# A change to a kernel

A Trainium2 kernel in raw Bass. Each change is traced through the code before it is run; then its result is given, and at the end why.

## The inputs

From the reference program:

~~~python
kernel_name = 'mk_seq_preln_d1_jaxref_r8_2a67a3'
~~~

The reference program's inputs, by name, type and shape:

~~~text
L0_attn_x: float32 [1, 2048, 128]
L0_attn_Wq: float32 [128, 128]
L0_attn_bq: float32 [128]
L0_attn_Wk: float32 [128, 128]
L0_attn_bk: float32 [128]
L0_attn_Wv: float32 [128, 128]
L0_attn_bv: float32 [128]
L0_attn_Wo: float32 [128, 128]
L0_attn_bo: float32 [128]
L0_attn_decay_params: float32 [16, 2]
L0_attn_mix_weights: float32 [16, 2]
L0_ffn_Wr: float32 [128, 8]
L0_ffn_br: float32 [8]
L0_ffn_W1: float32 [8, 128, 512]
L0_ffn_b1: float32 [8, 512]
L0_ffn_W2: float32 [8, 512, 128]
L0_ffn_b2: float32 [8, 128]
~~~

## The kernel

This version passes the check below. Parts that the changes do not touch are left out, as marked.

~~~python
from contextlib import ExitStack
import numpy as np
import concourse.bass as bass
from concourse import mybir
ALU = mybir.AluOpType
ACT = mybir.ActivationFunctionType
AX = mybir.AxisListType
F32 = mybir.dt.float32
BF16 = mybir.dt.bfloat16
F16 = mybir.dt.float16
F32R = mybir.dt.float32r
P = 128
S = 2048
E = 128
H, D, N = 16, 8, 2
T = S // P
QB = 512
NB = S // QB
BT = QB // P
X, F = 8, 512
FC = F // P
EPS = 1e-5
TOP_P = 0.8
WIDTHS = (1024, 512, 256, 128)
LV = len(WIDTHS)
V = LV + 1
ROWS = N * D
PAIRS = ((0, 0), (0, 1), (0, 2), (1, 0), (1, 1), (2, 0))
RUNS = ((0, 3), (3, 2), (5, 1))
KR = len(PAIRS) * ROWS
SH = KR + 3
ASLOTS, BSLOTS, PSLOTS = 3, 3, 6
U = 3
STEPS_IN_LOOP = 12
GROUP = 4
LAG = 3
EARLY = 1
AHEAD = 20
BUILD_ORDER = (V - 1,) + tuple(range(LV))
POOL_LINKS = 2 + N
UNITS = T * NB
BUILD_TICKS = (("base", (15,)), ("factor", (17, 21, 23, 25)), ("high", (27, 29, 31, 37, 39)),
               ("middle", (41, 43, 45, 47, 53)), ("powers", (59,)))
MAXIMA_SUMS = 2
def block_pieces(own, other, tile):
    if own != other:
        v = 0 if own // 2 != other // 2 else 1
        return [(v, 0, QB)]
    a = tile % BT
    return [(2, 256 * (1 - a // 2), 256), (3, 128 * (a ^ 1), 128), (V - 1, 128 * a, 128)]
def key_order(block):
    diag = [BT * block + a for a in range(BT)]
    rest = [j for j in range(T) if j // BT != block]
    out = []
    for a in range(BT):
        out += [diag[a]] + rest[3 * a:3 * a + 3]
    return out
def diagonals(n):
    return sum(key_order(u // T)[u % T] // BT == u // T for u in range(n))
def build_program(nc, a, out):
    ctx = ExitStack()
    with ctx:
        def sb(name, shape, dt=F32):
            return ctx.enter_context(nc.sbuf_tensor(name, shape, dt))
        def sem(name):
            return ctx.enter_context(nc.semaphore(name))
        xn = sb("xn", [P, T, E])
        ident = sb("ident", [P, P])
# ... lines 69 to 72 left out
        cols = sb("cols", [P, 8])
        wqk = sb("wqk", [P, H, 2 * ROWS])
# ... lines 75 to 81 left out
        mixt = sb("mixt", [P, H, 1 + N])
        mixh = sb("mixh", [P, 1 + N])
# ... lines 84 to 86 left out
        wst = sb("wst", [P, 2 * ROWS])
        masks = sb("masks", [P, U, P])
        maske = sb("maske", [P, 2, P])
        vals = sb("vals", [P, T, H, D])
        vh = sb("vh", [P, U, T, 32])
# ... lines 92 to 98 left out
        with ExitStack() as attention:
            def attn(name, shape, dt=F32):
                return attention.enter_context(nc.sbuf_tensor(name, shape, dt))
# ... lines 102 to 114 left out
        xL = sb("xL", [P, S], F32R)
# ... lines 116 to 118 left out
        xH = sb("xH", [P, S], F32R)
        SA = [ctx.enter_context(nc.psum_tensor(f"SA{i}", [P, QB], F32)) for i in range(ASLOTS)]
        SB = [ctx.enter_context(nc.psum_tensor(f"SB{i}", [P, QB], F32)) for i in range(BSLOTS)]
        PV = ctx.enter_context(nc.psum_tensor("PV", [P, QB], F32))
        MISC = ctx.enter_context(nc.psum_tensor("MISC", [P, QB], F32))
        in_x = [sem(f"in_x{i}") for i in range(NB)]
        in_c = sem("in_c")
# ... lines 126 to 128 left out
        ones_set = sem("ones_set")
# ... lines 130 to 132 left out
        normed = sem("normed")
        transposed = sem("transposed")
        xT_ready = sem("xT_ready")
        v_made = sem("v_made")
        v_ready = sem("v_ready")
        small = sem("small")
        small_act = sem("small_act")
        tables = sem("tables")
        wst_ready = sem("wst_ready")
        base_made = sem("base_made")
        base_ready = sem("base_ready")
        fac_ready = sem("fac_ready")
        maske_ready = sem("maske_ready")
        xs_ready = sem("xs_ready")
        high_ready = sem("high_ready")
        rest_ready = sem("rest_ready")
        middle_ready = sem("middle_ready")
        pool_chain = sem("pool_chain")
        parts_ready = sem("parts_ready")
        mask_ready = sem("mask_ready")
        staged = [sem(f"staged{s}") for s in range(U)]
        shifted = [sem(f"shifted{s}") for s in range(U)]
        a_made = sem("a_made")
        a_free = sem("a_free")
        a_masked = sem("a_masked")
        b_plain = sem("b_plain")
        b_raw = sem("b_raw")
# ... lines 160 to 162 left out
        pv_used = sem("pv_used")
# ... lines 164 to 171 left out
        x1_in, small_in, w1_in, w2_in = sem("x1_in"), sem("small_in"), sem("w1_in"), sem("w2_in")
        oT_made, oT_ready = sem("oT_made"), sem("oT_ready")
        wo_made, x1_ready = sem("wo_made"), sem("x1_ready")
        x1_biased = sem("x1_biased")
        lg_ready = sem("lg_ready")
        rt_made, rt_step, rt_act = sem("rt_made"), sem("rt_step"), sem("rt_act")
        gT_made, gT_ready = sem("gT_made"), sem("gT_ready")
        g_out = sem("g_out")
        g_in = [sem(f"g_in{i}") for i in range(NB * 2)]
        xL_ready = sem("xL_ready")
        w_rounded, w_split = sem("w_rounded"), sem("w_split")
        up_made = sem("up_made")
        up_out = sem("up_out")
        up_scaled = sem("up_scaled")
        h_high = sem("h_high")
        h_ready = sem("h_ready")
        h_free = sem("h_free")
        y_out, yT_made, y_done, stored = sem("y_out"), sem("yT_made"), sem("y_done"), sem("stored")
        n_consts = 8 * 16
        class Turn:
            def __init__(self, eng, index, value):
                self.eng, self.index, self.value = eng, index, value
        def count_turns(it, per_turn, n):
            if it is None:
                return n
            it.eng.reg_add(it.value, it.index * per_turn, n)
            return it.value
        def count(it, per_head, n):
            return count_turns(it, U * per_head, n)
        def apart(eng):
            eng.sem_inc(passed, 1)
        def head(it, k):
            return k if it is None else it.index * U + k
        def gathered(it, k):
            n = 16 * 2 * len(RUNS) * NB
            return count_turns(it, n, (k // U + 1) * n)
        def shifts(it, k):
            n = 16 * LV * NB
            return count_turns(it, n, (k // U + 1) * n)
        def turns(eng, body):
            value = eng.alloc_register("wait_value")
            with eng.Fori(0, STEPS_IN_LOOP // U) as index:
                body(Turn(eng, index, value), range(U))
            body(None, range(STEPS_IN_LOOP, H))
        def builds(it, k):
            return it is not None or k + U < H
# ... lines 218 to 243 left out
        def widen(ap, n):
            return ap.unsqueeze(2).broadcast_to([P, T, n])
# ... lines 246 to 248 left out
        FW = X * F
        x = f2[:, 0:T * E].rearrange("p (t e) -> p t e", e=E)
        x1 = vals[:].rearrange("p t h d -> p t (h d)")
# ... lines 252 to 259 left out
        wrv = f1[:, o1 + 32:o1 + 40]
# ... lines 261 to 263 left out
        lg = f1[:, o1 + 320:o1 + 448].rearrange("p (t x) -> p t x", x=X)
        gate = f1[:, o1 + 448:o1 + 576].rearrange("p (t x) -> p t x", x=X)
        rt1 = f1[:, o1 + 576:o1 + 592]
        rt2 = f1[:, o1 + 592:o1 + 608]
        cum = f1[:, o1 + 608:o1 + 736].rearrange("p (t x) -> p t x", x=X)
        eq0 = f1[:, o1 + 736:o1 + 864].rearrange("p (t x) -> p t x", x=X)
        oz = 2 * X * QB
        big1 = f0[:, oz:oz + T * X * X].rearrange("p (t a b) -> p t a b", a=X, b=X)
        big2 = f2[:, oz:oz + T * X * X].rearrange("p (t a b) -> p t a b", a=X, b=X)
        gateT = xn[:].rearrange("p t e -> p (t e)")
        free = parts[:].rearrange("p a v q -> p (a v q)").bitcast(F32)
        up = [free[:, 0:QB], free[:, QB:2 * QB], pvs[:, 0, :], pvs[:, 1, :]]
        hH, hL = ([hidden[:, part, i, :] for i in range(4)] for part in range(2))
        yT = probs[:, 2:2 + NB, :]
        block = ctx.enter_context(nc.Block())
        @block.sync
        def _(sp):
            for i in range(NB):
                sp.dma_start(x[:, BT * i:BT * (i + 1), :],
                             a["x"][QB * i:QB * (i + 1), :].rearrange("(t p) e -> p t e", p=P)).then_inc(in_x[i], 16)
            for dst, name in ((cols, "c_cols"), (dec, "dec"), (mixw, "mix"), (bqk, "bqk")):
                sp.dma_start(dst[:], a[name]).then_inc(in_t, 16)
            for dst, name in ((ident, "c_ident"), (wqk, "wqk"), (wv, "wv"), (bvo, "bvo"), (dist, "c_dist"),
                              (absd, "c_absd"), (groups, "c_groups"), (wo, "wo")):
                sp.dma_start(dst[:], a[name]).then_inc(in_c, 16)
            for s in range(U):
                sp.dma_start(stage[s][KR:P, 1], a["c_rest"]).then_inc(in_rest, 16)
            for s in range(U):
                if s == U - 1:
                    sp.wait_ge(normed, T)
                sp.dma_start(stage[s][SH:P, 0], a["c_rest"][SH - KR:]).then_inc(in_rest, 16)
            def gather(it, k):
                s = k % U
                sp.wait_ge(parts_ready, count(it, V, V * (k + 1)))
                for c, n in RUNS:
                    for side in range(2):
                        for i in range(NB):
                            p0 = 2 * ROWS * i + ROWS * side
                            src = parts[p0:p0 + ROWS, 0:n, :, :] if side else \
                                parts[p0:p0 + ROWS, PAIRS[c][0]:PAIRS[c][0] + 1, :, :].broadcast_to([ROWS, n, V, QB])
                            sp.dma_start(stage[s][ROWS * c:ROWS * (c + n), side, i, :, :],
                                         src).then_inc(staged[s], 16)
            def maxima_rows(it, k):
                s = k % U
                sp.wait_ge(nmT_ready, count(it, 1, k + 1))
                apart(sp)
                for i in range(NB):
                    for v in range(LV):
                        sp.dma_start(stage[s][KR:SH, 0, i, v, :], nmT[3 * BT * i:3 * BT * (i + 1), :])\
                            .then_inc(shifted[s], 16)
# ... lines 314 to 316 left out
            def turn(it, heads):
                for k in heads:
                    if it is not None or k + 1 < H:
                        maxima_rows(it, k + 1)
                    sp.wait_ge(exp_done, count(it, UNITS, UNITS * (k + 1) + BSLOTS))
                    apart(sp)
                    if builds(it, k):
                        gather(it, k + U)
                    if it is None and k == H - U:
                        sp.wait_ge(mask_ready, 2 * H)
                        sp.dma_start(x1, a["x"].rearrange("(t p) e -> p t e", p=P)).then_inc(x1_in, 16)
                        for dst, name, s in ((wrv, "wr", small_in), (brv, "br", small_in), (b1v, "b1", small_in),
                                             (b2v, "b2", small_in), (tiev, "c_tie", small_in), (w1, "w1", w1_in),
                                             (w2, "w2", w2_in)):
                            sp.dma_start(dst, a[name]).then_inc(s, 16)
            turns(sp, turn)
            sp.wait_ge(gT_ready, 4)
            sp.dma_start(a["scratch"], gateT[0:X, :]).then_inc(g_out, 16)
            sp.wait_ge(g_out, 16)
            for i in range(NB):
                if i >= 2:
                    sp.wait_ge(up_scaled, X * FC * (i - 1))
                for part, (e0, e1) in enumerate(((0, FIRST_GATES), (FIRST_GATES, X))):
                    sp.dma_start(gates[i][:, e0:e1, :], a["scratch"][e0:e1, QB * i:QB * (i + 1)].unsqueeze(0)
                                 .broadcast_to([P, e1 - e0, QB])).then_inc(g_in[2 * i + part], 16)
            for i in range(NB):
                sp.wait_ge(y_done, i + 1)
                sp.dma_start(out[QB * i:QB * (i + 1), :].rearrange("(t p) e -> p t e", p=P),
                             x1[:, BT * i:BT * (i + 1), :]).then_inc(stored, 16)
            sp.wait_ge(stored, 16 * NB)
        @block.gpsimd
        def _(pool):
            pool.memset(vh[:], 0.0).then_inc(ones_set, 1)
            pool.wait_ge(ones_set, 1)
            pool.memset(vh[:, :, :, D:D + 1], 1.0).then_inc(ones_set, 1)
            pool.sem_inc(o_ready, 1)
            pool.wait_ge(in_c, n_consts)
            pool.wait_ge(tables, 1)
            pool.wait_ge(v_ready, NB)
            def build(it, k):
                hd = head(it, k)
                done = [0]
                def link(ins):
                    done[0] += 1
                    ins.then_inc(pool_chain, 1)
                    pool.wait_ge(pool_chain, count(it, POOL_LINKS, POOL_LINKS * k + done[0]))
                if it is not None or k >= 1:
                    pool.wait_ge(base_made, count(it, 1, k))
                apart(pool)
                pool.tensor_copy(wst[:], wqk[:, bass.ds(hd, 1), :]).then_inc(wst_ready, 1)
                pool.wait_ge(base_ready, count(it, 1, k + 1))
                link(pool.tensor_copy(mixh[:], mixt[:, bass.ds(hd, 1), :]))
                if it is not None or k >= 1:
                    pool.wait_ge(parts_ready, count(it, V, V * k))
                apart(pool)
                pool.tensor_scalar(xs[:, V - 1, :], base[:], cols[:, 2:3], None, ALU.mult).then_inc(xs_ready, 1)
                link(pool.tensor_scalar(base[:], base[:], mixh[:, 0:1], None, ALU.mult))
                for v in range(LV):
                    pool.wait_ge(fac_ready, count(it, LV, LV * k + v + 1))
                    pool.tensor_tensor(xs[:, v, :], xs[:, v, :], base[:], ALU.mult).then_inc(xs_ready, 1)
                for n, v in enumerate(BUILD_ORDER):
                    pool.wait_ge(high_ready, count(it, V, V * k + n + 1))
                    pool.tensor_tensor(xs[:, v], xs[:, v], parts[:, 0, v], ALU.subtract).then_inc(rest_ready, 1)
                for n, v in enumerate(BUILD_ORDER):
                    pool.wait_ge(middle_ready, count(it, V, V * k + n + 1))
                    pool.tensor_tensor(parts[:, 2, v], xs[:, v], parts[:, 1, v], ALU.subtract)\
                        .then_inc(parts_ready, 1)
                pool.wait_ge(maske_ready, count(it, 1, k + 1))
                for n in range(N):
                    apart(pool)
                    link(pool.tensor_scalar(maske[:, n, :], maske[:, n, :], mixh[:, n + 1:n + 2], None, ALU.mult))
                if it is not None or k >= U:
                    pool.wait_ge(pv_used, count(it, UNITS, UNITS * (k - U + 1) + PSLOTS))
                pool.tensor_tensor(masks[:, k % U, :], maske[:, 0, :], maske[:, 1, :], ALU.add).then_inc(mask_ready, 1)
                pool.tensor_copy(vh[:, k % U, :, 0:D], x1[:, :, bass.ds(hd * D, D)]).then_inc(mask_ready, 1)
            for h in range(U):
                build(None, h)
            def output(it, k):
                hd = head(it, k)
                pool.wait_ge(rz_ready, count(it, 1, k + 1))
                pool.tensor_tensor(
                    xn[:, :, bass.ds(hd * D, D)], ou[:, :, 0:D],
                    widen(rz[:], D), ALU.mult).then_inc(o_ready, 1)
            def turn(it, heads):
                for k in heads:
                    if builds(it, k):
                        build(it, k + U)
                    output(it, k)
                    if it is None and k == H - 2:
                        pool.wait_ge(x1_in, 16)
                        pool.tensor_tensor(x1, x1, bvo[:, 1:2, :].broadcast_to([P, T, E]), ALU.add)\
                            .then_inc(x1_biased, 1)
            turns(pool, turn)
            for n, (whole, high, low) in enumerate(((w1, w1h, w1l), (w2, w2h, w2l))):
                pool.wait_ge(w_rounded, n + 1)
                pool.tensor_tensor(low, whole, high.bitcast(F32), ALU.subtract).then_inc(w_split, 1)
            for g in range(NB * X * FC):
                pool.wait_ge(h_high, g + 1)
                pool.tensor_tensor(hL[g % 4], up[g % 4], hH[g % 4].bitcast(F32), ALU.subtract).then_inc(h_ready, 1)
        @block.scalar
        def _(act):
# ... lines 418 to 423 left out
            act.wait_ge(bn_done, 2 * T)
            act.activation(rstd[:], mv[:, :, 1], ACT.Sqrt, bias=cols[:, 4:5]).then_inc(sqrt_done, 1)
            for g in range(NB):
                act.wait_ge(transposed, g + 1)
                act.activation(xT[:, QB * g:QB * (g + 1)], (MISC, PV)[g % 2][:, :], ACT.Copy).then_inc(xT_ready, 1)
            act.wait_ge(tables, 1)
            def build(it, k):
                hd = head(it, k)
                act.wait_ge(base_made, count(it, 1, k + 1))
                if it is not None or k >= 1:
                    act.wait_ge(xs_ready, count(it, V, V * k))
                act.activation(base[:], MISC[:, :], ACT.Identity, bias=bqk[:, bass.ds(hd, 1)],
                               scale=cols[:, 0:1]).then_inc(base_ready, 1)
            def factor(it, k, v):
                if v == 0 and (it is not None or k >= 1):
                    act.wait_ge(parts_ready, count(it, V, V * k))
                act.activation(xs[:, v, :], dist[:, QB * v:QB * (v + 1)], ACT.Exp,
                               scale=dec[:, bass.ds(head(it, k), 1)]).then_inc(fac_ready, 1)
            def high(it, k, v):
                act.wait_ge(xs_ready, count(it, V, V * k + v + 1))
                if v == 0 and (it is not None or k >= 1):
                    act.wait_ge(staged[(k - 1) % U], gathered(it, k - 1))
                act.activation(parts[:, 0, BUILD_ORDER[v], :], xs[:, BUILD_ORDER[v], :], ACT.Copy).then_inc(high_ready, 1)
            def middle(it, k, v):
                act.wait_ge(rest_ready, count(it, V, V * k + v + 1))
                act.activation(parts[:, 1, BUILD_ORDER[v], :], xs[:, BUILD_ORDER[v], :], ACT.Copy)\
                    .then_inc(middle_ready, 1)
            def powers(it, k):
                if it is not None or k >= 1:
                    act.wait_ge(mask_ready, count(it, 2, 2 * k))
                act.activation(maske[:, 0, :], absd[:], ACT.Exp, scale=dec[:, bass.ds(head(it, k) * 2 + H, 1)])
                act.activation(maske[:, 1, :], absd[:], ACT.Exp,
                               scale=dec[:, bass.ds(head(it, k) * 2 + (H + 1), 1)]).then_inc(maske_ready, 1)
            for h in range(U):
                build(None, h)
# ... lines 459 to 465 left out
            def turn(it, heads):
                units = [(k, n) for k in heads for n in range(UNITS)]
                for u in range(0, len(units), GROUP):
                    units[u], units[u + 1] = units[u + 1], units[u]
                for u, (k, n) in enumerate(units):
                    i, r = divmod(n, T)
                    if r % GROUP == 0:
                        act.wait_ge(b_diag, count(it, T, T * k + diagonals(n) + 1))
                    else:
                        act.wait_ge(b_plain, count(it, UNITS - T, (UNITS - T) * k + n - diagonals(n) + 1))
                    if r == LAG + 1 and u > T:
                        evacuate(it, *((k, i - 1) if i else (k - 1, NB - 1)))
                    act.wait_ge(pv_used, count(it, UNITS, k * UNITS + n + 1))
                    act.activation(probs[:, (k * UNITS + n) % PSLOTS, :], SB[(k * UNITS + n) % BSLOTS][:, :],
                                   ACT.Exp).then_inc(exp_done, 1)
                    if builds(it, k):
                        for task, when in BUILD_TICKS:
                            if n in when:
                                tasks = {"base": build, "factor": factor, "high": high, "middle": middle,
                                         "powers": powers}
                                which = (when.index(n),) if len(when) > 1 else ()
                                tasks[task](it, k + U, *which)
                evacuate(it, heads[-1], NB - 1)
            def evacuate(it, k, i):
                act.wait_ge(pv_used, count(it, UNITS, k * UNITS + T * (i + 1) + PSLOTS))
                act.wait_ge(pvs_free, count(it, NB, k * NB + i + 1))
                act.activation(pvs[:, i % 2, :], PV[:, :], ACT.Copy).then_inc(pv_out, 1)
            turns(act, turn)
            for g in range(NB):
                act.wait_ge(oT_made, g + 1)
                act.activation(xT[:, QB * g:QB * (g + 1)], SA[g % 2][:, :], ACT.Copy).then_inc(oT_ready, 1)
            act.wait_ge(w1_in, 16)
            act.activation(w1h, w1, ACT.Copy).then_inc(w_rounded, 1)
            act.wait_ge(bn_done, 4 * T)
            act.activation(rstd[:], mv[:, :, 1], ACT.Sqrt, bias=cols[:, 4:5]).then_inc(sqrt_done, 1)
            for g in range(NB):
                act.wait_ge(transposed, NB + g + 1)
                act.activation(xH[:, QB * g:QB * (g + 1)], SA[g % 2][:, :], ACT.Copy)\
                    .then_inc(xT_ready, 1)
            act.wait_ge(rt_step, 2)
            act.activation(lg[:], lg[:], ACT.Exp).then_inc(rt_act, 1)
            act.wait_ge(w2_in, 16)
            act.activation(w2h, w2, ACT.Copy).then_inc(w_rounded, 1)
            for g in range(NB):
                act.wait_ge(gT_made, g + 1)
                act.activation(gateT[0:X, QB * g:QB * (g + 1)], SB[g % 2][0:X, :], ACT.Copy).then_inc(gT_ready, 1)
            def high_part(g):
                act.wait_ge(up_scaled, g + 1)
                if g >= 4:
                    act.wait_ge(h_free, g - 3)
                act.activation(hH[g % 4], up[g % 4], ACT.Copy).then_inc(h_high, 1)
            def y_copy(i):
                act.wait_ge(h_free, X * FC * (i + 1))
                act.activation(yT[:, i, :], (PV, MISC)[i % 2][:, :], ACT.Copy).then_inc(y_out, 1)
            for g in range(NB * X * FC):
                i, u = divmod(g, X * FC)
                e, c = divmod(u, FC)
                act.wait_ge(up_made, g + 1)
                if g >= 4:
                    act.wait_ge(h_ready, g - 3)
                act.activation(up[g % 4], SA[g % 3][:, :], ACT.Relu, bias=b1v[:, e, c:c + 1]).then_inc(up_out, 1)
                if g >= 1:
                    high_part(g - 1)
# ... lines 529 to 533 left out
        def _(pe):
            pe.sem_inc(pv_used, PSLOTS)
            pe.sem_inc(pvs_free, 2)
            pe.wait_ge(in_c, n_consts)
            for g in range(NB):
                pe.wait_ge(normed, BT * (g + 1))
                if g >= 2:
                    pe.wait_ge(xT_ready, g - 1)
                for t in range(BT):
                    mm = pe.transpose((MISC, PV)[g % 2][:, P * t:P * (t + 1)], xn[:, BT * g + t, :], ident[:])
                mm.then_inc(transposed, 1)
            for g in range(NB):
                pe.wait_ge(xT_ready, g + 1)
                for t in range(BT):
                    c = BT * g + t
                    mm = pe.matmul((SA[0], SA[1], SA[2], SB[0])[g][:, P * t:P * (t + 1)], xT[:, P * c:P * (c + 1)],
                                   wv[:], start=True, stop=True, skip_group_check=True)
                mm.then_inc(v_made, 1)
            def base_product(it, k):
                pe.wait_ge(wst_ready, count(it, 1, k + 1))
                for i in range(NB):
                    mm = pe.matmul(MISC[32 * i:32 * (i + 1), :], wst[:], xT[:, QB * i:QB * (i + 1)],
                                   start=True, stop=True, skip_group_check=True)
                mm.then_inc(base_made, 1)
            pe.wait_ge(xT_ready, NB)
            base_product(None, 0)
            def rows(s, used, side, v, token, n):
                c0 = token % QB
                return stage[s][0:used, side, token // QB, v, c0:c0 + n]
            def a_unit(it, k, n):
                i, b = divmod(n, NB)
                s = k % U
                g = (k * UNITS + n)
                pe.wait_ge(a_free, count(it, UNITS, g + 1))
                bank = SA[g % ASLOTS]
                for v, c0, cn in block_pieces(i // BT, b, i):
                    mm = pe.matmul(bank[:, c0:c0 + cn], rows(s, KR, 0, v, P * i, P),
                                   rows(s, KR, 1, v, QB * b + c0, cn),
                                   start=True, stop=True, skip_group_check=True)
                mm.then_inc(a_made, 1)
            def maxima(it, k):
                pe.wait_ge(nm_step, count(it, 5, 5 * (k + 1)))
                apart(pe)
                pe.transpose(MISC[:, :].bitcast(BF16)[0:3 * T, 0:P], nmp[:].rearrange("p b a t -> p (b a t)"), identb[:])\
                  .then_inc(nmT_made, 1)
# ... lines 579 to 592 left out
            def turn(it, heads):
                for what, k, n in timeline(it, heads):
# ... lines 595 to 609 left out
                    elif what == "shift":
# ... lines 611 to 615 left out
                        pe.matmul(SB[(k * UNITS + n) % BSLOTS][:, c0:c0 + P], stage[s][KR:SH, 1, 0, 0, 0:P],
                                  stage[s][KR:SH, 0, i, 0, c0:c0 + P], start=False, stop=True,
                                  skip_group_check=True).then_inc(b_diag, 1)
                    elif what == "a":
                        m = n + AHEAD
# ... lines 621 to 630 left out
                    elif what == "pv":
                        i, r = divmod(GROUP * n, T)
                        if n == 0:
                            pe.wait_ge(mask_ready, count(it, 2, 2 * (k + 1)))
                        if r == 0:
                            pe.wait_ge(pv_out, count(it, NB, k * NB + i + 1))
                        pe.wait_ge(exp_done, count(it, UNITS, k * UNITS + GROUP * (n + 1) + BSLOTS))
                        for c in range(GROUP):
                            pe.matmul(PV[32 * c:32 * (c + 1), :], vh[:, s, key_order(i)[r + c], :],
                                      probs[:, (k * UNITS + GROUP * n + c) % PSLOTS, :],
                                      start=(r == 0), stop=(r == T - GROUP), skip_group_check=True)\
                                .then_inc(pv_used, 1)
                    elif what == "sum":
                        i, t = divmod(n, BT)
                        if t == 0:
                            pe.wait_ge(pv_out, count(it, NB, k * NB + i + 2))
                            pe.wait_ge(ou_step, count(it, NB, NB * k + i + 1))
                            if i == 0 and builds(it, k):
                                pe.wait_ge(base_ready, count(it, 1, k + U + 1))
                            if i == MAXIMA_SUMS and (it is not None or k + 1 < H):
                                pe.wait_ge(nmT_ready, count(it, 1, k + 2))
                        mm = pe.matmul(MISC[:, (D + 1) * t:(D + 1) * (t + 1)], pvs[:, i % 2, P * t:P * (t + 1)],
                                       groups[:], start=True, stop=True, skip_group_check=True)
                        if t == BT - 1:
                            mm.then_inc(pvs_free, 1)
            turns(pe, turn)
            pe.wait_ge(o_ready, H + 1)
            for g in range(NB):
                if g >= 2:
                    pe.wait_ge(oT_ready, g - 1)
                for t in range(BT):
                    mm = pe.transpose(SA[g % 2][:, P * t:P * (t + 1)], xn[:, BT * g + t, :], ident[:])
                mm.then_inc(oT_made, 1)
            for g in range(NB):
                pe.wait_ge(oT_ready, g + 1)
                if g >= 2:
                    pe.wait_ge(x1_ready, g - 1)
                for t in range(BT):
                    c = BT * g + t
                    mm = pe.matmul(SB[g % 2][:, P * t:P * (t + 1)], xT[:, P * c:P * (c + 1)], wo[:],
                                   start=True, stop=True, skip_group_check=True)
                mm.then_inc(wo_made, 1)
            for g in range(NB):
                pe.wait_ge(normed, T + BT * (g + 1))
                if g >= 2:
                    pe.wait_ge(xL_ready, g - 1)
                for t in range(BT):
                    mm = pe.transpose(SA[g % 2][:, P * t:P * (t + 1)], xn[:, BT * g + t, :], ident[:])
                mm.then_inc(transposed, 1)
            pe.wait_ge(xL_ready, NB)
            pe.wait_ge(small_in, 16 * 5)
            for t in range(T):
                for low, part in enumerate((xH, xL)):
                    mm = pe.matmul(SA[2][:, X * t:X * (t + 1)], part[:, P * t:P * (t + 1)].bitcast(F32), wrv,
                                   start=not low, stop=bool(low), skip_group_check=True)
            mm.then_inc(rt_made, 1)
            pe.wait_ge(rt_step, RT_STEPS)
            for g in range(NB):
                if g >= 2:
                    pe.wait_ge(gT_ready, g - 1)
                for t in range(BT):
                    mm = pe.transpose(SB[g % 2][0:X, P * t:P * (t + 1)], gate[:, BT * g + t, :], ident[:])
                mm.then_inc(gT_made, 1)
            total = NB * X * FC
            def split_product(bank, w_parts, x_parts, start, stop):
                for n, (w, x) in enumerate(((0, 0), (0, 1), (1, 0))):
                    mm = pe.matmul(bank[:, :], w_parts[w], x_parts[x],
                                   start=start and n == 0, stop=stop and n == 2, skip_group_check=True)
                return mm
            def up_product(g):
                i, u = divmod(g, X * FC)
                e, c = divmod(u, FC)
                if g == 0:
                    pe.wait_ge(w_split, 1)
                if g >= 3:
                    pe.wait_ge(up_out, g - 2)
                chunk, block = slice(P * c, P * (c + 1)), slice(QB * i, QB * (i + 1))
                split_product(SA[g % 3], (w1h[:, e, chunk], w1l[:, e, chunk]), (xH[:, block], xL[:, block]),
                              True, True).then_inc(up_made, 1)
            def down_product(g):
                i, u = divmod(g, X * FC)
                e, c = divmod(u, FC)
                bank = (PV, MISC)[i % 2]
                if g == 0:
                    pe.wait_ge(w_split, 2)
                if u == 0:
                    if i >= 2:
                        pe.wait_ge(y_out, i - 1)
                    pe.wait_ge(gT_ready, NB)
                    pe.matmul(bank[:, :], b2v, gateT[0:X, QB * i:QB * (i + 1)], start=True, stop=False,
                              skip_group_check=True)
                pe.wait_ge(h_ready, g + 1)
                split_product(bank, (w2h[:, e, c, :], w2l[:, e, c, :]), (hH[g % 4], hL[g % 4]),
                              False, u == X * FC - 1).then_inc(h_free, 1)
            def y_transposes(i):
                pe.wait_ge(y_out, i + 1)
                if i >= 2:
                    pe.wait_ge(y_done, i - 1)
                for t in range(BT):
                    mm = pe.transpose(SB[i % 2][:, P * t:P * (t + 1)], yT[:, i, P * t:P * (t + 1)], ident[:])
                mm.then_inc(yT_made, 1)
            for g in range(total + DOWN_LAG):
                if g < total:
                    up_product(g)
                if g >= DOWN_LAG:
                    down_product(g - DOWN_LAG)
                    if (g - DOWN_LAG) % (X * FC) == 5 and g > X * FC:
                        y_transposes((g - DOWN_LAG) // (X * FC) - 1)
            y_transposes(NB - 1)
        @block.vector
        def _(dve):
            dve.sem_inc(a_free, ASLOTS)
            dve.sem_inc(ou_step, 1)
            def step_of(s, count, ins):
                count[0] += 1
                ins.then_inc(s, 1)
                dve.wait_ge(s, count[0])
            for g in range(NB):
# ... lines 749 to 768 left out
            def statistics(src, g):
                for t in range(BT * g, BT * (g + 1)):
                    dve.bn_stats(stats[:, t, :], src[:, t, :]).then_inc(bn_done, 1)
            def normalise(src, part):
                dve.wait_ge(bn_done, 2 * T * part + T)
                for t in range(T):
                    dve.bn_aggr(mv[:, t, :], stats[:, t, :]).then_inc(bn_done, 1)
                dve.wait_ge(sqrt_done, part + 1)
                dve.reciprocal(rstd[:], rstd[:]).then_inc(rstd_ready, 1)
                dve.wait_ge(rstd_ready, part + 1)
                for t in range(T):
                    dve.tensor_scalar(xn[:, t, :], src[:, t, :], mv[:, t, 0:1], rstd[:, t:t + 1],
                                      ALU.subtract, ALU.mult).then_inc(normed, 1)
            normalise(x, 0)
            dve.wait_ge(in_c, n_consts)
            dve.tensor_copy(identb[:], ident[:])
            for g in range(NB):
                dve.wait_ge(v_made, g + 1)
                bank = (SA[0], SA[1], SA[2], SB[0])[g]
                for t in range(BT):
                    ins = dve.tensor_tensor(vals[:, BT * g + t, :, :].rearrange("p h d -> p (h d)"),
                                            bank[:, P * t:P * (t + 1)], bvo[:, 0, :], ALU.add)
                ins.then_inc(v_ready, 1)
            def a_max(it, k, n):
                i, b = divmod(n, NB)
                g = k * UNITS + n
                bank = SA[g % ASLOTS]
                dve.wait_ge(a_made, count(it, UNITS, g + 1))
                if b == i // BT:
                    if n == 0:
                        dve.wait_ge(mask_ready, count(it, 2, 2 * (k + 1)))
                    tile = bank[:, P * (i % BT):P * (i % BT + 1)]
                    dve.tensor_tensor(tile, tile, masks[:, k % U, :], ALU.mult).then_inc(a_masked, 1)
                    dve.wait_ge(a_masked, count(it, T, k * T + i + 1))
                dve.tensor_reduce(mx[:, n:n + 1], bank[:, :], AX.X, ALU.max).then_inc(a_free, 1)
            def finish(it, k):
                c = [0]
                def link(ins):
                    c[0] += 1
                    ins.then_inc(nm_step, 1)
                    dve.wait_ge(nm_step, count(it, 5, 5 * k + c[0]))
                dve.wait_ge(a_free, count(it, UNITS, (k + 1) * UNITS + ASLOTS))
# ... lines 811 to 817 left out
            def maxima_out(it, k):
                dve.wait_ge(nmT_made, count(it, 1, k + 1))
                if it is not None or k >= 1:
                    dve.wait_ge(shifted[(k - 1) % U], shifts(it, k - 1))
                dve.tensor_copy(nmT[:], MISC[:, :].bitcast(BF16)[0:3 * T, 0:P]).then_inc(nmT_ready, 1)
            def first_maxima():
                for n in range(UNITS):
                    a_max(None, 0, n)
                finish(None, 0)
                maxima_out(None, 0)
                for n in range(AHEAD):
                    a_max(None, 1, n)
            first_maxima()
            def mask(it, k, n):
                i, r = divmod(n, T)
                j = key_order(i)[r]
                if j // BT != i:
                    return
                c0 = P * (j % BT)
                tile = SB[(k * UNITS + n) % BSLOTS][:, c0:c0 + P]
                dve.wait_ge(b_raw, count(it, T, k * T + diagonals(n) + 1))
                dve.tensor_tensor(tile, tile, masks[:, k % U, :], ALU.mult).then_inc(b_masked, 1)
            def turn(it, heads):
                units = [(k, n) for k in heads for n in range(UNITS)]
                order = timeline(it, heads)
                for u in range(EARLY):
                    mask(it, *units[u])
                for what, k, n in order:
                    if what == "b":
                        u = (k - heads[0]) * UNITS + n + EARLY
                        if u < len(units):
                            mask(it, *units[u])
                    elif what == "a":
                        m = n + AHEAD
                        a_max(it, k + 1 + m // UNITS, m % UNITS)
                        if m == UNITS - 1:
                            finish(it, k + 1)
                    elif what == "maxima":
                        maxima_out(it, k + 1)
                    elif what == "sum" and n % BT == BT - 1:
                        i = n // BT
                        dve.wait_ge(pvs_free, count(it, NB, k * NB + i + 3))
                        if i == 0:
                            dve.wait_ge(o_ready, count(it, 1, k + 1))
                        dve.tensor_copy(ou[:, BT * i:BT * (i + 1), :],
                                        MISC[:, 0:BT * (D + 1)].rearrange("p (t d) -> p t d", t=BT))\
                            .then_inc(ou_step, 1)
                        if i == NB - 1:
                            dve.wait_ge(ou_step, count(it, NB, NB * (k + 1) + 1))
                            dve.reciprocal(rz[:], ou[:, :, D]).then_inc(rz_ready, 1)
# ... lines 868 to 871 left out
                rows = x1[:, BT * g:BT * (g + 1), :]
                dve.tensor_tensor(rows, rows, SB[g % 2][:, :].rearrange("p (t e) -> p t e", e=E), ALU.add)\
                   .then_inc(x1_ready, 1)
                dve.wait_ge(x1_ready, g + 1)
                statistics(x1, g)
            normalise(x1, 1)
            for g in range(NB):
                block = slice(QB * g, QB * (g + 1))
                dve.wait_ge(xT_ready, NB + g + 1)
                dve.tensor_tensor(xL[:, block], SA[g % 2][:, :], xH[:, block].bitcast(F32), ALU.subtract)\
                    .then_inc(xL_ready, 1)
            c = [0]
            def link(ins):
                step_of(rt_step, c, ins)
            dve.wait_ge(rt_made, 1)
            dve.wait_ge(small_in, 16 * 5)
            dve.tensor_tensor(lg[:], SA[2][:, 0:T * X].rearrange("p (t x) -> p t x", x=X),
                              brv.unsqueeze(1).broadcast_to([P, T, X]), ALU.add).then_inc(lg_ready, 1)
            dve.wait_ge(lg_ready, 1)
            link(dve.tensor_reduce(rt1, lg[:], AX.X, ALU.max))
            link(dve.tensor_tensor(lg[:], lg[:], widen(rt1, X), ALU.subtract))
            dve.wait_ge(rt_act, 1)
            link(dve.tensor_reduce(rt1, lg[:], AX.X, ALU.add))
            link(dve.reciprocal(rt2, rt1))
# ... lines 896 to 910 left out
            def add_y(i):
                dve.wait_ge(yT_made, i + 1)
                rows = x1[:, BT * i:BT * (i + 1), :]
                dve.tensor_tensor(rows, rows, SB[i % 2][:, :].rearrange("p (t e) -> p t e", e=E), ALU.add)\
                   .then_inc(y_done, 1)
# ... lines 916 to 928 left out
DOWN_LAG = 4
FIRST_GATES = 2
RT_STEPS = 16
def kernel(**inputs):
# ... lines 933 to 935 left out
    def everywhere(v):
        return np.broadcast_to(v, (P,) + v.shape)
    def qk_rows(q, k):
        q, k = (np.repeat(m.reshape(H, 1, D, -1), N, 1) for m in (q, k))
        return np.stack([q, k], 1).reshape(H, 2 * ROWS, -1)
    wqk = qk_rows(g["attn_Wq"], g["attn_Wk"]).transpose(2, 0, 1)
    bqk = np.tile(qk_rows(g["attn_bq"], g["attn_bk"])[:, :, 0].T, (NB, 1))
    dec = g["attn_decay_params"]
    by_row = np.tile(np.repeat(dec.T, D, 0), (2 * NB, 1))
# ... lines 945 to 948 left out
    cols = np.zeros((P, 8), np.float32)
# ... lines 950 to 956 left out
    arrays = {
# ... lines 958 to 969 left out
        "c_groups": np.tile(np.eye(2 * ROWS, D + 1, dtype=np.float32), (NB, 1)),
# ... lines 971 to 978 left out
    for name, v in arrays.items():
        feed[f"in_{name}"] = np.ascontiguousarray(v)
        aps[name] = nc.dram_tensor(f"in_{name}", v.shape, mybir.dt.from_np(v.dtype), kind="ExternalInput").ap()
    aps["scratch"] = nc.dram_tensor("scratch", (X, S), F32, kind="Internal").ap()
    out = nc.dram_tensor("out", (S, E), F32, kind="ExternalOutput").ap()
# ... lines 984 to 987 left out
~~~

## The check

Each version is built for the chip and then run in the instruction-level simulator with its race detector on. The run must end, and the outputs must be finite and agree with the reference within bounds. A version can fail by a data race, a semaphore race, a deadlock, NaN or inf, wrong values, a read of memory that it has not written, or a refusal by the build. The simulator fills memory that was never written with NaN and refuses most reads of bytes that still belong to an earlier tile.

## Change 1, to the kernel above

~~~diff
--- before.py
+++ after.py
@@ -147,7 +147,7 @@
         high_ready = sem("high_ready")
         rest_ready = sem("rest_ready")
         middle_ready = sem("middle_ready")
-        pool_chain = sem("pool_chain")
+        build_chain = sem("build_chain")
         parts_ready = sem("parts_ready")
         mask_ready = sem("mask_ready")
         staged = [sem(f"staged{s}") for s in range(U)]
@@ -178,6 +178,7 @@
         gT_made, gT_ready = sem("gT_made"), sem("gT_ready")
         g_out = sem("g_out")
         g_in = [sem(f"g_in{i}") for i in range(NB * 2)]
+        x2T_ready = sem("x2T_ready")
         xL_ready = sem("xL_ready")
         w_rounded, w_split = sem("w_rounded"), sem("w_split")
         up_made = sem("up_made")
@@ -270,11 +271,48 @@
         oz = 2 * X * QB
         big1 = f0[:, oz:oz + T * X * X].rearrange("p (t a b) -> p t a b", a=X, b=X)
         big2 = f2[:, oz:oz + T * X * X].rearrange("p (t a b) -> p t a b", a=X, b=X)
+        x2T = xn[:].rearrange("p t e -> p (t e)")
         gateT = xn[:].rearrange("p t e -> p (t e)")
         free = parts[:].rearrange("p a v q -> p (a v q)").bitcast(F32)
         up = [free[:, 0:QB], free[:, QB:2 * QB], pvs[:, 0, :], pvs[:, 1, :]]
         hH, hL = ([hidden[:, part, i, :] for i in range(4)] for part in range(2))
         yT = probs[:, 2:2 + NB, :]
+        def build_vectors(eng, it, k):
+            hd = head(it, k)
+            done = [0]
+            def link(ins):
+                done[0] += 1
+                ins.then_inc(build_chain, 1)
+                eng.wait_ge(build_chain, count(it, POOL_LINKS, POOL_LINKS * k + done[0]))
+            if it is not None or k >= 1:
+                eng.wait_ge(base_made, count(it, 1, k))
+            apart(eng)
+            eng.tensor_copy(wst[:], wqk[:, bass.ds(hd, 1), :]).then_inc(wst_ready, 1)
+            eng.wait_ge(base_ready, count(it, 1, k + 1))
+            link(eng.tensor_copy(mixh[:], mixt[:, bass.ds(hd, 1), :]))
+            if it is not None or k >= 1:
+                eng.wait_ge(parts_ready, count(it, V, V * k))
+            apart(eng)
+            eng.tensor_scalar(xs[:, V - 1, :], base[:], cols[:, 2:3], None, ALU.mult).then_inc(xs_ready, 1)
+            link(eng.tensor_scalar(base[:], base[:], mixh[:, 0:1], None, ALU.mult))
+            for v in range(LV):
+                eng.wait_ge(fac_ready, count(it, LV, LV * k + v + 1))
+                eng.tensor_tensor(xs[:, v, :], xs[:, v, :], base[:], ALU.mult).then_inc(xs_ready, 1)
+            for n, v in enumerate(BUILD_ORDER):
+                eng.wait_ge(high_ready, count(it, V, V * k + n + 1))
+                eng.tensor_tensor(xs[:, v], xs[:, v], parts[:, 0, v], ALU.subtract).then_inc(rest_ready, 1)
+            for n, v in enumerate(BUILD_ORDER):
+                eng.wait_ge(middle_ready, count(it, V, V * k + n + 1))
+                eng.tensor_tensor(parts[:, 2, v], xs[:, v], parts[:, 1, v], ALU.subtract)\
+                    .then_inc(parts_ready, 1)
+            eng.wait_ge(maske_ready, count(it, 1, k + 1))
+            for n in range(N):
+                apart(eng)
+                link(eng.tensor_scalar(maske[:, n, :], maske[:, n, :], mixh[:, n + 1:n + 2], None, ALU.mult))
+            if it is not None or k >= U:
+                eng.wait_ge(pv_used, count(it, UNITS, UNITS * (k - U + 1) + PSLOTS))
+            eng.tensor_tensor(masks[:, k % U, :], maske[:, 0, :], maske[:, 1, :], ALU.add).then_inc(mask_ready, 1)
+            eng.tensor_copy(vh[:, k % U, :, 0:D], x1[:, :, bass.ds(hd * D, D)]).then_inc(mask_ready, 1)
         block = ctx.enter_context(nc.Block())
         @block.sync
         def _(sp):
@@ -350,47 +388,9 @@
             pool.wait_ge(ones_set, 1)
             pool.memset(vh[:, :, :, D:D + 1], 1.0).then_inc(ones_set, 1)
             pool.sem_inc(o_ready, 1)
-            pool.wait_ge(in_c, n_consts)
-            pool.wait_ge(tables, 1)
-            pool.wait_ge(v_ready, NB)
-            def build(it, k):
-                hd = head(it, k)
-                done = [0]
-                def link(ins):
-                    done[0] += 1
-                    ins.then_inc(pool_chain, 1)
-                    pool.wait_ge(pool_chain, count(it, POOL_LINKS, POOL_LINKS * k + done[0]))
-                if it is not None or k >= 1:
-                    pool.wait_ge(base_made, count(it, 1, k))
-                apart(pool)
-                pool.tensor_copy(wst[:], wqk[:, bass.ds(hd, 1), :]).then_inc(wst_ready, 1)
-                pool.wait_ge(base_ready, count(it, 1, k + 1))
-                link(pool.tensor_copy(mixh[:], mixt[:, bass.ds(hd, 1), :]))
-                if it is not None or k >= 1:
-                    pool.wait_ge(parts_ready, count(it, V, V * k))
-                apart(pool)
-                pool.tensor_scalar(xs[:, V - 1, :], base[:], cols[:, 2:3], None, ALU.mult).then_inc(xs_ready, 1)
-                link(pool.tensor_scalar(base[:], base[:], mixh[:, 0:1], None, ALU.mult))
-                for v in range(LV):
-                    pool.wait_ge(fac_ready, count(it, LV, LV * k + v + 1))
-                    pool.tensor_tensor(xs[:, v, :], xs[:, v, :], base[:], ALU.mult).then_inc(xs_ready, 1)
-                for n, v in enumerate(BUILD_ORDER):
-                    pool.wait_ge(high_ready, count(it, V, V * k + n + 1))
-                    pool.tensor_tensor(xs[:, v], xs[:, v], parts[:, 0, v], ALU.subtract).then_inc(rest_ready, 1)
-                for n, v in enumerate(BUILD_ORDER):
-                    pool.wait_ge(middle_ready, count(it, V, V * k + n + 1))
-                    pool.tensor_tensor(parts[:, 2, v], xs[:, v], parts[:, 1, v], ALU.subtract)\
-                        .then_inc(parts_ready, 1)
-                pool.wait_ge(maske_ready, count(it, 1, k + 1))
-                for n in range(N):
-                    apart(pool)
-                    link(pool.tensor_scalar(maske[:, n, :], maske[:, n, :], mixh[:, n + 1:n + 2], None, ALU.mult))
-                if it is not None or k >= U:
-                    pool.wait_ge(pv_used, count(it, UNITS, UNITS * (k - U + 1) + PSLOTS))
-                pool.tensor_tensor(masks[:, k % U, :], maske[:, 0, :], maske[:, 1, :], ALU.add).then_inc(mask_ready, 1)
-                pool.tensor_copy(vh[:, k % U, :, 0:D], x1[:, :, bass.ds(hd * D, D)]).then_inc(mask_ready, 1)
-            for h in range(U):
-                build(None, h)
+            pool.wait_ge(mask_ready, 2)
+            for h in range(1, U):
+                build_vectors(pool, None, h)
             def output(it, k):
                 hd = head(it, k)
                 pool.wait_ge(rz_ready, count(it, 1, k + 1))
@@ -400,7 +400,7 @@
             def turn(it, heads):
                 for k in heads:
                     if builds(it, k):
-                        build(it, k + U)
+                        build_vectors(pool, it, k + U)
                     output(it, k)
                     if it is None and k == H - 2:
                         pool.wait_ge(x1_in, 16)
@@ -500,8 +500,10 @@
             act.activation(rstd[:], mv[:, :, 1], ACT.Sqrt, bias=cols[:, 4:5]).then_inc(sqrt_done, 1)
             for g in range(NB):
                 act.wait_ge(transposed, NB + g + 1)
-                act.activation(xH[:, QB * g:QB * (g + 1)], SA[g % 2][:, :], ACT.Copy)\
-                    .then_inc(xT_ready, 1)
+                block = slice(QB * g, QB * (g + 1))
+                act.activation(x2T[:, block], SA[g % 2][:, :], ACT.Copy).then_inc(x2T_ready, 1)
+                act.wait_ge(x2T_ready, g + 1)
+                act.activation(xH[:, block], x2T[:, block], ACT.Copy).then_inc(xT_ready, 1)
             act.wait_ge(rt_step, 2)
             act.activation(lg[:], lg[:], ACT.Exp).then_inc(rt_act, 1)
             act.wait_ge(w2_in, 16)
@@ -670,28 +672,12 @@
                     mm = pe.matmul(SB[g % 2][:, P * t:P * (t + 1)], xT[:, P * c:P * (c + 1)], wo[:],
                                    start=True, stop=True, skip_group_check=True)
                 mm.then_inc(wo_made, 1)
-            for g in range(NB):
-                pe.wait_ge(normed, T + BT * (g + 1))
-                if g >= 2:
-                    pe.wait_ge(xL_ready, g - 1)
-                for t in range(BT):
-                    mm = pe.transpose(SA[g % 2][:, P * t:P * (t + 1)], xn[:, BT * g + t, :], ident[:])
-                mm.then_inc(transposed, 1)
-            pe.wait_ge(xL_ready, NB)
-            pe.wait_ge(small_in, 16 * 5)
-            for t in range(T):
-                for low, part in enumerate((xH, xL)):
-                    mm = pe.matmul(SA[2][:, X * t:X * (t + 1)], part[:, P * t:P * (t + 1)].bitcast(F32), wrv,
-                                   start=not low, stop=bool(low), skip_group_check=True)
-            mm.then_inc(rt_made, 1)
-            pe.wait_ge(rt_step, RT_STEPS)
-            for g in range(NB):
-                if g >= 2:
-                    pe.wait_ge(gT_ready, g - 1)
-                for t in range(BT):
-                    mm = pe.transpose(SB[g % 2][0:X, P * t:P * (t + 1)], gate[:, BT * g + t, :], ident[:])
-                mm.then_inc(gT_made, 1)
-            total = NB * X * FC
+            def router_product(g):
+                pe.wait_ge(x2T_ready, g + 1)
+                pe.wait_ge(small_in, 16 * 5)
+                for t in range(BT * g, BT * (g + 1)):
+                    pe.matmul(SA[2][:, X * t:X * (t + 1)], x2T[:, P * t:P * (t + 1)], wrv,
+                              start=True, stop=True, skip_group_check=True).then_inc(rt_made, 1)
             def split_product(bank, w_parts, x_parts, start, stop):
                 for n, (w, x) in enumerate(((0, 0), (0, 1), (1, 0))):
                     mm = pe.matmul(bank[:, :], w_parts[w], x_parts[x],
@@ -707,6 +693,27 @@
                 chunk, block = slice(P * c, P * (c + 1)), slice(QB * i, QB * (i + 1))
                 split_product(SA[g % 3], (w1h[:, e, chunk], w1l[:, e, chunk]), (xH[:, block], xL[:, block]),
                               True, True).then_inc(up_made, 1)
+            for g in range(NB):
+                pe.wait_ge(normed, T + BT * (g + 1))
+                if g >= 2:
+                    pe.wait_ge(x2T_ready, g - 1)
+                for t in range(BT):
+                    mm = pe.transpose(SA[g % 2][:, P * t:P * (t + 1)], xn[:, BT * g + t, :], ident[:])
+                mm.then_inc(transposed, 1)
+                if g >= 1:
+                    router_product(g - 1)
+            router_product(NB - 1)
+            pe.wait_ge(xL_ready, NB)
+            up_product(0)
+            up_product(1)
+            pe.wait_ge(rt_step, RT_STEPS)
+            for g in range(NB):
+                if g >= 2:
+                    pe.wait_ge(gT_ready, g - 1)
+                for t in range(BT):
+                    mm = pe.transpose(SB[g % 2][0:X, P * t:P * (t + 1)], gate[:, BT * g + t, :], ident[:])
+                mm.then_inc(gT_made, 1)
+            total = NB * X * FC
             def down_product(g):
                 i, u = divmod(g, X * FC)
                 e, c = divmod(u, FC)
@@ -730,7 +737,7 @@
                     mm = pe.transpose(SB[i % 2][:, P * t:P * (t + 1)], yT[:, i, P * t:P * (t + 1)], ident[:])
                 mm.then_inc(yT_made, 1)
             for g in range(total + DOWN_LAG):
-                if g < total:
+                if 2 <= g < total:
                     up_product(g)
                 if g >= DOWN_LAG:
                     down_product(g - DOWN_LAG)
@@ -789,6 +796,9 @@
                     ins = dve.tensor_tensor(vals[:, BT * g + t, :, :].rearrange("p h d -> p (h d)"),
                                             bank[:, P * t:P * (t + 1)], bvo[:, 0, :], ALU.add)
                 ins.then_inc(v_ready, 1)
+            dve.wait_ge(v_ready, NB)
+            dve.wait_ge(ones_set, 2)
+            build_vectors(dve, None, 0)
             def a_max(it, k, n):
                 i, b = divmod(n, NB)
                 g = k * UNITS + n
@@ -878,12 +888,12 @@
             for g in range(NB):
                 block = slice(QB * g, QB * (g + 1))
                 dve.wait_ge(xT_ready, NB + g + 1)
-                dve.tensor_tensor(xL[:, block], SA[g % 2][:, :], xH[:, block].bitcast(F32), ALU.subtract)\
+                dve.tensor_tensor(xL[:, block], x2T[:, block], xH[:, block].bitcast(F32), ALU.subtract)\
                     .then_inc(xL_ready, 1)
             c = [0]
             def link(ins):
                 step_of(rt_step, c, ins)
-            dve.wait_ge(rt_made, 1)
+            dve.wait_ge(rt_made, T)
             dve.wait_ge(small_in, 16 * 5)
             dve.tensor_tensor(lg[:], SA[2][:, 0:T * X].rearrange("p (t x) -> p t x", x=X),
                               brv.unsqueeze(1).broadcast_to([P, T, X]), ALU.add).then_inc(lg_ready, 1)
~~~

### Trace

1. Diff, in order.
   - `pool_chain` is renamed `build_chain`; semaphore `x2T_ready` is added; `x2T` views `xn` flat, as `gateT` does.
   - The Pool's `build` becomes the shared `build_vectors(eng, it, k)`.
   - Pool loses waits `in_c`, `tables` and `v_ready`, gains `mask_ready >= 2`, and builds heads 1 and 2 first.
   - ACT copies `SA[g % 2]` to `x2T`, waits `x2T_ready`, then makes `xH` from `x2T`.
   - PE: router products run per block from `x2T` into `SA[2]`, one `rt_made` each; the `SA` reuse wait becomes `x2T_ready`; `up_product(0)` and `(1)` move before `rt_step`; the main loop skips them.
   - DVE waits `v_ready` and `ones_set`, builds head 0, takes `xL` from `x2T`, and waits `rt_made >= T`.

2. Chain arithmetic. For k=0 `link` runs for the `mixh` copy, the `base` scale and two `maske` scales: 4 = `POOL_LINKS` = 2 + N. DVE waits 1 to 4. Pool at k=1 waits 5 to 8, at k=2 waits 9 to 12. Looped heads reach Pool with its own `Turn` register. The totals equal the old ones.

3. Can Pool increments meet a DVE wait, now that both raise `wst_ready`, `xs_ready`, `rest_ready`, `parts_ready`, `mask_ready` and `build_chain`? Pool's first shared increment comes after `pool.wait_ge(mask_ready, 2)`. Before that only DVE raises `mask_ready`: once for `masks`, once for `vh`. Value 2 needs both, and they are DVE's last two instructions of the build. The Trainium skill states that VectorE's queue is strict FIFO. Pool at k=1 also waits `base_made >= 1` and `parts_ready >= 5`. SP's gather of head 0 at 5, ACT's `powers` of head 1 at 2 and PE at `wst_ready` 1 can be met only by DVE's increments. The two producers are separated in time.

4. Inputs of DVE's build. `wst` reads `wqk`, and `dve.wait_ge(in_c, n_consts)` stands earlier on DVE. `mixt` belongs to the tables, and DVE has no `tables` wait of its own. Is its read ordered? The `mixh` copy follows `base_ready >= 1`; ACT's `build(None, 0)` comes after `act.wait_ge(tables, 1)`, so the order carries through ACT even where DVE itself produced the tables. `vals` is read after `v_ready >= 4`. `vh` is written after `ones_set >= 2`, past both Pool memsets.

5. Same-engine read after write on DVE, where the Trainium skill warns that the drain does not protect.
   - `base` scaled, then used in `xs[:, v] * base`: `link` waits for completion.
   - `xs[:, 4]` written with the first `xs_ready`, then reduced by `parts[:, 0, 4]`: DVE waits `high_ready` 1, which ACT gives after `xs_ready` 1; `BUILD_ORDER[0]` is 4, so the indices match.
   - Rest to low part: `middle_ready` follows ACT's `rest_ready` wait.
   - `mixh` and `maske` go through `link`; `masks` is read by `a_max` after `mask_ready >= 2`.
   - The unscaled `base` read comes just before the in-place `base` scale: a read followed by a write with no wait between, the same pair as in the Pool's old `build`.

   Every true dependency has its wait.

6. Removed Pool waits. `in_c`, `tables` and `v_ready` are covered transitively: DVE waited for `in_c` and `v_ready` and, through `base_ready`, follows `tables`, all before `mask_ready` reaches 2. Pool's rewrite of `wst`, `xs`, `mixh` and `maske` for k=1 follows DVE's use by the same wait. Operands are SBUF with `[P, 1]` scalars of fp32 data; the narrow `parts` output is in SBUF, so the PSUM write rule does not apply.

7. Can startup deadlock? DVE needs `base_ready` 1, so ACT needs `base_made` 1, so PE needs `wst_ready` 1 (DVE, already issued) and `xT_ready` 4. DVE needs nothing from its own `a_max`. If left-out ACT or PE lines put head 1 work between, head 1's `wst` already followed head 0's `mask_ready` on the Pool, so that dependency is old. `a_max` at n=0 waited for `mask_ready` 2 before too. The left-out startup loops cannot gain a cycle from this move. `passed` gets DVE increments; no printed line waits on it.

8. `x2T` over `xn`: does ACT overwrite tiles still needed? Block 0 is tiles 0 to 3, written after `transposed >= 5`, raised by the transpose of tile 3; matmuls complete in program order. DVE may still be normalising tiles 4 to 15, which are disjoint. Block 2 covers tiles 8 to 11, after `transposed` 7; block 3 covers 12 to 15, after 8. The second ACT copy waits `x2T_ready >= g + 1`. DVE waits `xT_ready >= 4 + g + 1`, raised after both copies.

9. `gateT` shares the same bytes, rows 0 to 7. Its first write waits `gT_made` 1, after `rt_step >= 16`, after `rt_made >= 16`, after every router read; DVE's `xL` reads precede the router steps and PE waited `xL_ready` 4. ACT's own `xH` reads reached DVE through `xT_ready`. No reader remains.

10. PSUM. Transposes for g=2 rewrite `SA[0]` after `x2T_ready >= 1`; g=3 rewrites `SA[1]` after 2. Only ACT reads these now, since `xL` uses `x2T`. Router products write 8 columns each, t=0 at 0..7, t=15 at 120..127 of `SA[2]`, each a complete group, so clearing bits costs nothing. `rt_made` counts 4 × 4 = 16 = T. fp32 `x2T` against fp32 `wrv` is a matched pair with K=128.

11. Early up products. `up_product(0)` writes `SA[0]`, `(1)` writes `SA[1]`, after `xL_ready` 4, hence after ACT's last copies. `up_product(2)` takes `SA[2]` without a wait of its own, but stands after `rt_step >= 16`, past DVE's read into `lg`. `up_product(3)` waits `up_out` 1. `w_split` 1 needs Pool after ACT's `w_rounded` 1, which precedes the ACT transposes. `2 <= g < total` leaves each product once, so `up_made` still reaches 128. ACT reaches the up loop later without needing a third product.

12. Router order: PE issues transposes of block 1 before `router_product(0)` waits `x2T_ready` 1, and ACT needs only `transposed` 5. The last, `router_product(3)`, waits 4. `block` in ACT is a local slice; the decorators use the outer name. `total` is set before its loop. Values: `xH + xL` still reconstruct fp32 data, and the router takes the unsplit value.

13. Weighing: no step ends in a failure. The riskiest new access is DVE's read of `mixt` and its sharing of build semaphores with Pool; `eng.wait_ge(base_ready, ...)` behind ACT's `tables` wait closes the first, and `pool.wait_ge(mask_ready, 2)` closes the second. The remainder is left-out lines touching `tables`, `passed` or `rt_made`. The forecast is a pass.

Verdict before the run: it passes the check (chance of passing: 88 in 100).

### Result

The version passed the check.

## Why change 1 passed

A near version failed with a data race:

~~~text
PsumBankConflict: PSUM bank conflict (core 0): DVE READ(SA0) and the earlier Activation READ(SA0) both use PSUM bank 0, partitions 0-31, and nothing orders them: the earlier instruction is Activation instruction #1375 and engine DVE is only synchronized with Activation instructions through #1374.
Prior Instruction I-3410 : ACT Activation out=[dt.float32@xn_set:[[2048, 128], [1, 512]]] in=[dt.float32@SA0_set:[[512, 128], [1, 512]], 0, 1, 0] func=ActivationFunctionType.Copy  update:S[x2T_ready]++1
[cut]
~~~

From that version to this one:

~~~diff
--- before.py
+++ after.py
@@ -501,6 +501,8 @@
             for g in range(NB):
                 act.wait_ge(transposed, NB + g + 1)
-                act.activation(xH[:, QB * g:QB * (g + 1)], SA[g % 2][:, :], ACT.Copy).then_inc(xT_ready, 1)
-                act.activation(x2T[:, QB * g:QB * (g + 1)], SA[g % 2][:, :], ACT.Copy).then_inc(x2T_ready, 1)
+                block = slice(QB * g, QB * (g + 1))
+                act.activation(x2T[:, block], SA[g % 2][:, :], ACT.Copy).then_inc(x2T_ready, 1)
+                act.wait_ge(x2T_ready, g + 1)
+                act.activation(xH[:, block], x2T[:, block], ACT.Copy).then_inc(xT_ready, 1)
             act.wait_ge(rt_step, 2)
             act.activation(lg[:], lg[:], ACT.Exp).then_inc(rt_act, 1)
@@ -695,5 +697,4 @@
                 pe.wait_ge(normed, T + BT * (g + 1))
                 if g >= 2:
-                    pe.wait_ge(xL_ready, g - 1)
                     pe.wait_ge(x2T_ready, g - 1)
                 for t in range(BT):
@@ -888,5 +889,5 @@
                 block = slice(QB * g, QB * (g + 1))
                 dve.wait_ge(xT_ready, NB + g + 1)
-                dve.tensor_tensor(xL[:, block], SA[g % 2][:, :], xH[:, block].bitcast(F32), ALU.subtract)\
+                dve.tensor_tensor(xL[:, block], x2T[:, block], xH[:, block].bitcast(F32), ALU.subtract)\
                     .then_inc(xL_ready, 1)
             c = [0]
~~~

The easiest place to break is the two-engine use of the transposed block. In this version ACT reads the bank once, `act.activation(x2T[:, block], SA[g % 2][:, :], ACT.Copy)`, waits for `x2T_ready` at `g + 1`, and makes `xH` from SBUF. DVE waits `xT_ready` at `NB + g + 1`, raised after both copies, and subtracts from `x2T[:, block]`. No DVE read of `SA[0]` or `SA[1]` is left there, so PE's reuse needs only `x2T_ready` at `g - 1`.

The near version made `xH` first and raised `xT_ready` with it, then read the bank again for `x2T`. DVE, released by `xT_ready`, read `SA[g % 2]` beside that second read. The message names I-3410, the copy into `xn` that raises `x2T_ready`, as Activation #1375, and says DVE is synchronized only through #1374, likely the `xH` copy. The rule, from the message, is that two engines' accesses to one bank and quadrant need an order, reads included. The Trainium skill's PSUM page measured the same pairing on trn2 as a collision with wrong data; the near version on a chip is not run.

The other large move, head 0's build on DVE, is kept apart by `pool.wait_ge(mask_ready, 2)`.

The trace in hindsight. The forecast was right. Step 10 decided the place where the near version failed: `x2T_ready` at 1 and 2 suffices for blocks 2 and 3 because only ACT reads those banks. Step 8 adds that `xT_ready` comes after both copies.



Recounted: 4 links per head, Pool waits 5 to 8 and 9 to 12, `rt_made` 16, `xT_ready` 5 to 8 for DVE, 128 up products.

Step 4 rested on left-out lines for who writes `mixt` before `tables`, and step 7 for the startup loops; the pass settles both for the checker. Step 13 ranked the build semaphores above the bank shared by ACT and DVE, though it was the latter that broke in the near version.

To carry over. When a change adds a second copy out of a PSUM bank, check that the semaphore releasing another engine to that bank and quadrant is raised only once the last read of it is complete, since two engines' reads also conflict; or check that the other engine now reads an SBUF copy.
